# A change to a kernel

A Trainium2 kernel in raw Bass. Each change is traced through the code before it is run; then its result is given, and at the end why.

## The inputs

From the reference program:

~~~python
kernel_name = 'mk_xattn_seq_d1_seqx_r8_e6c2ed'
_drawn_inputs = setup_inputs
def setup_inputs(seed: int=0):
    np.random.seed(seed)
    _w = jnp.asarray
    def _rec_inputs():
        import jax
        import jax.numpy as jnp
        _rk = jax.random.key(seed)
        x = -0.0002928 + 1 * jax.random.normal(jax.random.fold_in(_rk, 1), (16, 100, 128), jnp.float32)
        _lenS = 100 - jax.random.randint(jax.random.fold_in(_rk, 7), (16,), 0, max(1, 100 // 4) + 1, jnp.int32)
        _lenS2 = 1444 - jax.random.randint(jax.random.fold_in(_rk, 8), (16,), 0, max(1, 1444 // 4) + 1, jnp.int32)
        _ctx_1024P = jax.random.normal(jax.random.fold_in(_rk, 11), (16, 16, 128), jnp.float32)
        _ctx_1024c = jax.random.dirichlet(jax.random.fold_in(_rk, 511), 0.3 * jnp.ones((16,), jnp.float32), (16, 1444))
        _ctx_1024t = jnp.einsum('bsk,bkd->bsd', _ctx_1024c, _ctx_1024P)
        _ctx_1024t = _ctx_1024t * jax.lax.rsqrt(jnp.mean(jnp.square(_ctx_1024t)) + 1e-12) * 0.953939
        ctx_1024 = -1.39393e-06 + 0.999914 * (_ctx_1024t + 0.3 * jax.random.normal(jax.random.fold_in(_rk, 611), (16, 1444, 128), jnp.float32))
        return (x, ctx_1024)
    x, ctx_1024 = _rec_inputs()
    def _L0_xattn_setup():
        import jax, jax.numpy as jnp
        import numpy as np
        B, L, D_E = (2, 256, 128)
        H, D_Q = (16, 64)
        EPS = 1e-05
        key = jax.random.key(seed)
        ks = jax.random.split(key, 12)
        s_in = 1.0 / np.sqrt(D_E)
        s_mid = 1.0 / np.sqrt(H * D_Q)
        return {'pre_q': jax.random.normal(ks[0], (B, L, D_E), jnp.float32), 'pre_k': jax.random.normal(ks[1], (B, L, D_E), jnp.float32), 'Wq': jax.random.normal(ks[2], (D_E, H * D_Q), jnp.float32) * s_in, 'bq': jnp.zeros((H * D_Q,), jnp.float32), 'Wk': jax.random.normal(ks[3], (D_E, H * D_Q), jnp.float32) * s_in, 'bk': jnp.zeros((H * D_Q,), jnp.float32), 'Wv': jax.random.normal(ks[4], (D_E, H * D_Q), jnp.float32) * s_in, 'bv': jnp.zeros((H * D_Q,), jnp.float32), 'Wo': jax.random.normal(ks[5], (H * D_Q, D_E), jnp.float32) * s_mid, 'bo': jnp.zeros((D_E,), jnp.float32), 'gamma': jnp.ones((D_E,), jnp.float32), 'beta': jnp.zeros((D_E,), jnp.float32)}
    _L0_xattn_all = _L0_xattn_setup()
    _L0_xattn_in = {k: v for k, v in _L0_xattn_all.items() if k in ('Wq', 'bq', 'Wk', 'bk', 'Wv', 'bv', 'Wo', 'bo', 'gamma', 'beta')}
    del _L0_xattn_all
    return {'x': x, 'ctx_1024': ctx_1024, 'L0_xattn_Wq': _L0_xattn_in['Wq'], 'L0_xattn_bq': _L0_xattn_in['bq'], 'L0_xattn_Wk': _L0_xattn_in['Wk'], 'L0_xattn_bk': _L0_xattn_in['bk'], 'L0_xattn_Wv': _L0_xattn_in['Wv'], 'L0_xattn_bv': _L0_xattn_in['bv'], 'L0_xattn_Wo': _L0_xattn_in['Wo'], 'L0_xattn_bo': _L0_xattn_in['bo'], 'L0_xattn_gamma': _L0_xattn_in['gamma'], 'L0_xattn_beta': _L0_xattn_in['beta']}
def setup_inputs(seed=0):
    import zlib
    import numpy as np
    out = dict(_drawn_inputs(seed))
    spreads = {'L0_xattn_bq': (0.0, 0.417),
     'L0_xattn_bk': (0.0, 0.8),
     'L0_xattn_bv': (0.0, 0.1),
     'L0_xattn_bo': (0.0, 0.1),
     'L0_xattn_gamma': (1.0, 0.2),
     'L0_xattn_beta': (0.0, 0.1)}
    factors = {}
    for name, (base, spread) in spreads.items():
        noise = np.random.default_rng([zlib.crc32(name.encode()), seed]).standard_normal(out[name].shape)
        drawn = base * np.exp(spread * noise) if base else spread * noise
        out[name] = jnp.asarray(drawn.astype(out[name].dtype))
    for name, factor in factors.items():
        out[name] = (out[name] * factor).astype(out[name].dtype)
    return out
~~~

## The kernel

This version passes the check below. Parts that the changes do not touch are left out, as marked.

~~~python
from contextlib import ExitStack
import concourse.bass as bass
from concourse import mybir
ALU = mybir.AluOpType
ACT = mybir.ActivationFunctionType
AX = mybir.AxisListType
F32 = mybir.dt.float32
F32R = mybir.dt.float32r
F16 = mybir.dt.float16
P = 128
HEAD_DIM = 64
EPS = 1e-5
RMAX = bass.bass_isa.ReduceOp.max
C_RANGE = 2.0 ** 14
P_RANGE = 2.0 ** 14
C_LEAST = 1e-30
UNROLL = 2
def cross_attention_kernel(nc, x, ctx_in, Wq, bq, Wk, bk, Wv, bv, Wo, bo, gamma, beta, out):
    B, QL, D = x.shape
    KL = ctx_in.shape[1]
    H = Wq.shape[1] // HEAD_DIM
    D_H = H * HEAD_DIM
    PAIRS = H // 2
    ROWS = H * QL
    KT = -(-KL // P)
    KTAIL = KL - (KT - 1) * P
    assert 3 * KTAIL <= P
    NBLK = -(-ROWS // P)
    ROW0 = [min(P * j, ROWS - P) for j in range(NBLK)]
    NEW_ROWS = [P] * (NBLK - 1) + [ROWS - P * (NBLK - 1)]
    KEYW = 482
    KEYCUT = [0, KEYW, KL - KEYW]
    TWICE = 3 * KEYW - KL
    LAG = 4
    LOADS = 6
    TG = 4
    NT = KT // TG
    HG = 4
    NG = H // HG
    SLOTS = UNROLL * NBLK
    TURNS = B // UNROLL
    CT_AT = 0
    FIN_AT = LAG
    G_AT = FIN_AT + NG
    ROWS_AT = G_AT
    NORM_AT = ROWS_AT + 2
    CMAX_AT = FIN_AT
    SCALE_AT = CMAX_AT + NT + 1
    CHI_AT = SCALE_AT + 1
    LOAD_AT = FIN_AT
    STORE_AT = NBLK - 1
    with ExitStack() as es:
        def sb(name, shape, dt=F32):
            return es.enter_context(nc.sbuf_tensor(name, shape, dt))
        def sem(name):
            return es.enter_context(nc.semaphore(name))
        ident = sb("ident", [P, P])
        w_t = [sb(f"w_t{i}", [P, PAIRS, P]) for i in range(3)]
        wo_sb = sb("wo_sb", [P, PAIRS, P])
        gb_raw = sb("gb_raw", [P, H])
        bv_sb = sb("bv_sb", [P, PAIRS])
        bv_wide = sb("bv_wide", [P, PAIRS, P])
        rows_sb = sb("rows_sb", [1, 3, P])
        ones_row = sb("ones_row", [1, P])
        table = sb("table", [P, 1])
        ones_pp = sb("ones_pp", [P, P])
        x_sb = sb("x_sb", [QL, B, D])
        xT = sb("xT", [P, B, QL])
        a_sb = sb("a_sb", [P, H, P])
        m_sb = sb("m_sb", [P, H, P])
        gb_sb = sb("gb_sb", [P, H])
        rows_b = sb("rows_b", [P, 3, P])
        c_raw = sb("c_raw", [P, 2, KT, D])
        c_hl = sb("c_hl", [P, 2, KT, 2 * D], F16)
        c_tail = sb("c_tail", [P, 2, D], F16)
        c_max = sb("c_max", [P, 4])
        c_scaled = sb("c_scaled", [P, KT * D])
# ... lines 78 to 82 left out
        g_raw = sb("g_raw", [P, H, QL])
# ... lines 84 to 108 left out
        ps = es.enter_context(nc.psum_tensor("ps", [P, 8, 512], F32))
        O_BANK, JOB_BANK = 6, 7
        s_w = [[sem(f"w_loaded{i}_{half}") for half in range(2)] for i in range(3)]
        s_small = sem("small_loaded")
        s_x = [sem(f"x_loaded{i}") for i in range(2)]
# ... lines 114 to 119 left out
        s_part = sem("hi_part_ready")
        s_am = sem("context_group_max")
        s_cm = sem("context_partition_max")
        s_ca = sem("context_max")
        s_us = sem("unscale_ready")
        s_al = sem("alpha_ready")
        s_chi = sem("context_hi_ready")
        s_cs = sem("context_scaled")
        s_cl = sem("context_lo_steps")
        s_fill = sem("prologue_bank_filled")
        s_evd = sem("prologue_bank_emptied_by_vector")
        s_eva = sem("prologue_bank_emptied_by_scalar")
        s_xres = sem("residual_ready")
        s_bq = sem("bq_loaded")
        s_bvl = sem("bv_loaded")
        s_wb = sem("wk_times_bq")
        s_gb = sem("gb_ready")
        s_g0 = sem("first_queries_split")
        s_chl = sem("context_split")
# ... lines 139 to 154 left out
        s_gj = sem("queries_projected")
        s_gv = sem("queries_copied")
        s_fin = sem("output_projected")
        s_z = sem("residual_added")
# ... lines 159 to 167 left out
        XG = 4
        J_X = 4
        J_A = J_X + 1
        J_C = J_A + NG
        J_G = J_C + NT
        J_V = J_G + NG
        J_X1 = J_V + 2
        J_M = J_X1 + 1
        J_R = J_M + NG
        J_X2 = J_R + 1
        N_PRO = J_X2 + B // XG - 2
        ONCE = {0: J_V, 1: J_V + 1, CT_AT + NT: J_X1, NBLK - 1: J_R, NBLK + CT_AT + NT: J_X2, 2 * NBLK - 1: J_X2 + 1}
        ONCE.update({FIN_AT + g: J_M + g for g in range(NG)})
        N_SMALL = 4
        BY_SCALAR = [1, 3, J_A + 1, J_A + 3, J_V, J_V + 1, J_M, J_M + 1, J_R]
        BY_VECTOR = [k for k in range(N_PRO) if k not in BY_SCALAR]
        WARM_UP = 12
        def job_bank(k):
            return ps[:, k % 8 if k < J_V else O_BANK if k < J_X1 else JOB_BANK, :]
        SCALE = float(HEAD_DIM) ** -0.5
        def every_other(g):
            first = g // 2 * 2 * HG + g % 2
            return slice(first, first + 2 * HG - 1, 2)
        def context_landed(b, par):
            return 16 * LOADS * (b // UNROLL + 1) if isinstance(b, int) else 8 * LOADS * (b - par) + 16 * LOADS
        def exists(k, slot, first, last):
            return (slot >= k or not first) and (slot - k < SLOTS or not last)
        def places(last):
            return range(SLOTS + (LAG if last else 0))
        def halves(t, slot):
            return 16 * (t * SLOTS // 2 + slot // 2 + 1) if isinstance(t, int) else 8 * SLOTS * t + 16 * (slot // 2 + 1)
        def batch_of(t, slot):
            return t * UNROLL + slot // NBLK
        def buffer_of(slot):
            j = slot % NBLK
            return j if j < 4 else (j - 4) % 3
        def previous(t, slot):
            return (t, slot) if slot >= 0 else (t - 1, slot + SLOTS)
        def emptied(eng, k):
            if k in BY_VECTOR:
                eng.wait_ge(s_evd, BY_VECTOR.index(k) + 1)
            else:
                eng.wait_ge(s_eva, BY_SCALAR.index(k) + 1)
        def wait_apart(eng, counter, value):
            eng.wait_ge(counter, value)
            if not isinstance(value, int):
                eng.sem_inc(s_idle, 1)
        block = es.enter_context(nc.Block())
        def turns(eng, step):
            step(0, True, False)
            with eng.Fori(1, TURNS - 1) as t:
                step(t, False, False)
            step(TURNS - 1, False, True)
        @block.sync
        def _(sp):
# ... lines 223 to 248 left out
            def transpose_parts(n, slot, parts, out, s_ready, s_done, has_older):
                par = slot % 2
                for counter in s_ready:
                    wait_apart(sp, counter, n + 1)
                if has_older:
                    wait_apart(sp, s_pv, n - 1)
                sp.dma_start_transpose(out[:, par, :, :], parts[:, par, 0:out.shape[2] * P]).then_inc(s_done[par], 16)
            def step(t, first, last):
                b_next = [t * UNROLL + u + UNROLL if first or last else sp.snap(t * UNROLL + u + UNROLL)
                          for u in range(UNROLL)]
                b_done = [t * UNROLL + u - 1 if first or last else sp.snap(t * UNROLL + u - 1)
                          for u in range(UNROLL)]
                for slot in places(last):
                    n, j, u = t * SLOTS + slot, slot % NBLK, slot // NBLK
                    b = t * UNROLL + u
                    if exists(2, slot, first, last):
                        transpose_parts(n - 2, (slot - 2) % SLOTS, p_lo, pt_lo, (s_lo, s_pt), s_tl, not first or slot > 3)
                    if exists(1, slot, first, last):
                        transpose_parts(n - 1, (slot - 1) % SLOTS, p_hi, pt_hi, (s_hi,), s_th, not first or slot > 2)
                    if LOAD_AT <= j < LOAD_AT + NT and slot < SLOTS and not last:
                        if j == LOAD_AT:
                            wait_apart(sp, s_chl, b + 1)
                            if first and u == 0:
                                sp.wait_ge(s_fill, J_C + NT)
                            else:
                                wait_apart(sp, s_ctj, NT * b)
                        load_context(b_next[u], u, j - LOAD_AT)
                    if j == STORE_AT and slot < SLOTS and not (first and u == 0):
                        wait_apart(sp, s_y, b + 1)
                        sp.dma_start(out[bass.ds(b_done[u], 1), :, :].rearrange("o q d -> q o d"),
                                     y[:, (u + 1) % 2:(u + 1) % 2 + 1, :]).then_inc(s_out[(u + 1) % 2], 16)
# ... lines 280 to 282 left out
            sp.wait_ge(s_out[0], 16 * TURNS)
            sp.wait_ge(s_out[1], 16 * (TURNS + 1))
        @block.tensor
        def _(pe):
            def take(k):
                if k == J_V:
                    emptied(pe, J_G + 2)
                elif k == J_X1:
                    pe.wait_ge(s_cts, NT)
                elif k == J_R:
                    pe.wait_ge(s_gv, NG)
                elif k == J_X2:
                    pe.wait_ge(s_cts, 2 * NT)
                elif k == J_X2 + 1:
                    pe.wait_ge(s_gv, 2 * NG)
                elif k >= 8:
                    emptied(pe, k - 1 if k > J_V else k - 8)
                return job_bank(k)
            def half_rows(h):
                return slice(HEAD_DIM * (h % 2), HEAD_DIM * (h % 2) + HEAD_DIM)
            def transpose_context(bank, par, g):
                for c in range(TG):
                    mm = pe.transpose(bank[:, c * P:(c + 1) * P], c_raw[:, par, TG * g + c, :], ident[:, :])
                return mm
            def project_queries(bank, b, g):
                for c in range(HG):
                    mm = pe.matmul(bank[:, c * QL:(c + 1) * QL], a_sb[:, HG * g + c, :],
                                   xT[:, bass.ds(b, 1), :].rearrange("p o q -> p (o q)"), start=True, stop=True)
                return mm
            def project_out(bank, par, heads):
                for h in heads:
                    mm = pe.matmul(bank[0:QL, 0:P], o_t[:, par, h * QL:(h + 1) * QL], m_sb[:, h, :],
                                   start=(h == 0), stop=(h == H - 1), skip_group_check=True)
                return mm
            def transpose_weights(i, half, k):
                bank = take(k)
                pe.wait_ge(s_w[i][half], 16)
                for c in range(4):
                    col = (4 * half + c) * P
                    mm = pe.transpose(bank[:, c * P:(c + 1) * P], w_raw[i][:, col:col + P], ident[:, :])
                mm.then_inc(s_fill, 1)
            def transpose_x(g, k):
                bank = take(k)
                for c in range(XG):
                    mm = pe.transpose(bank[:, c * QL:(c + 1) * QL], x_sb[:, XG * g + c, :], ident[0:QL, 0:QL])
                mm.then_inc(s_fill, 1)
            def head_products(lhs, rhs, g, k):
                bank = take(k)
                for c, h in enumerate(range(H)[every_other(g)]):
                    mm = pe.matmul(bank[:, c * P:(c + 1) * P], lhs[half_rows(h), h // 2, :],
                                   rhs[half_rows(h), h // 2, :], start=True, stop=True)
                mm.then_inc(s_fill, 1)
            pe.wait_ge(s_ident, 1)
            for _ in range(WARM_UP):
                pe.transpose(ps[:, JOB_BANK, 0:P], ident[:, :], ident[:, :])
            for half in range(2):
                for i in range(2):
                    transpose_weights(i, half, 2 * half + i)
            pe.wait_ge(s_x[0], 16)
            transpose_x(0, J_X)
            for k in range(J_X):
# ... lines 344 to 408 left out
            def heads_ready(slot):
                rows = [min(P * (s - LAG - NBLK), ROWS) for s in (slot - 1, slot)]
                return range(rows[0] // QL if slot > NBLK + ROWS_AT + 1 else 0, rows[1] // QL)
            def step(t, first, last):
                for slot in places(last):
                    n, j, u = t * SLOTS + slot, slot % NBLK, slot // NBLK
                    b = t * UNROLL + u
                    if exists(0, slot, first, last):
                        if j == 0 and not (first and u == 0):
                            pe.wait_ge(s_cts, NT * b)
                        if first and slot == 1:
                            for k in (J_C + 2, J_G, J_G + 1):
                                emptied(pe, k)
                        g = (ROW0[j] + P - 1) // (HG * QL)
                        if first and slot == 0:
                            pe.wait_ge(s_g0, 1)
                        elif j == 0 or g > (ROW0[j - 1] + P - 1) // (HG * QL):
                            pe.wait_ge(s_gs, NG * b + g)
                        scores(n, slot, not first or slot > 1)
                    if first and slot == LAG:
                        emptied(pe, J_X1 - 1)
                    if exists(LAG, slot, first, last):
                        weigh(n - LAG, *previous(t, slot - LAG), first and slot == LAG)
                    if last and slot > NBLK + ROWS_AT:
                        if slot == NBLK + ROWS_AT + 1:
                            pe.wait_ge(s_z, B - 1)
                        project_out(ps[:, JOB_BANK, :], u_last, heads_ready(slot))
                    if slot >= SLOTS:
                        continue
                    if first and slot in ONCE:
                        once(ONCE[slot])
                    bank = ps[:, JOB_BANK, :]
                    ahead, behind = not (last and u == UNROLL - 1), not (first and u == 0)
                    if CT_AT <= j < CT_AT + NT and ahead:
                        if j == CT_AT:
                            emptied(pe, J_G + 3 if first and u == 0 else J_R if first else N_PRO - 1)
                            if behind:
                                pe.wait_ge(s_gv, NG * b)
                            pe.wait_ge(s_c[(u + 1) % 2], 16 * LOADS * (t + 1 + u))
                        else:
                            pe.wait_ge(s_cts, NT * b + j - CT_AT)
                        transpose_context(bank, (u + 1) % 2, j - CT_AT).then_inc(s_ctj, 1)
                    elif FIN_AT <= j < G_AT and behind:
                        if j == FIN_AT:
                            if first:
                                for k in range(J_M, J_X2 + 1):
                                    emptied(pe, k)
                            if ahead:
                                pe.wait_ge(s_cts, NT * (b + 1))
                            pe.wait_ge(s_ot, NBLK * b)
                        mm = project_out(bank, (u + 1) % 2, range(HG * (j - FIN_AT), HG * (j - FIN_AT + 1)))
                        if j == G_AT - 1:
                            mm.then_inc(s_fin, 1)
                    elif G_AT <= j < G_AT + NG and ahead:
                        if j > G_AT:
                            pe.wait_ge(s_gv, NG * b + j - G_AT)
                        elif behind:
                            pe.wait_ge(s_z, b)
                        else:
                            emptied(pe, J_R - 1)
                        project_queries(bank, b + 1, j - G_AT).then_inc(s_gj, 1)
            pe.wait_ge(s_evd, BY_VECTOR.index(J_C + NT - 1) + 1)
            turns(pe, step)
            pe.wait_ge(s_ot, NBLK * B)
            project_out(ps[:, JOB_BANK, :], u_last, heads_ready(SLOTS + LAG)).then_inc(s_fin, 1)
        def empty_prologue(eng, jobs, s_done, copy, scaled):
            for k in jobs:
                eng.wait_ge(s_fill, k + 1)
                bank = job_bank(k)
                if k < J_X:
                    last = copy(w_t[k % 2][:, 4 * (k // 2):4 * (k // 2) + 4, :], split(bank, 4, P))
                elif k == J_X:
                    last = copy(xT[:, 0:XG, :], split(bank, XG, QL))
                elif k < J_C:
                    last = scaled(a_sb[:, every_other(k - J_A), :], split(bank, HG, P), SCALE)
                elif k < J_X1:
                    last = copy(w_t[2][:, 4 * (k - J_V):4 * (k - J_V) + 4, :], split(bank, 4, P))
                elif k == J_R:
                    last = copy(rows_b[:, :, :], split(bank, 3, P))
                elif J_M <= k < J_R:
                    last = scaled(m_sb[:, every_other(k - J_M), :], split(bank, HG, P), 1.0 / P_RANGE)
                else:
                    g = 1 if k == J_X1 else k - J_X2 + 2
                    last = copy(xT[:, XG * g:XG * g + XG, :], split(bank, XG, QL))
                last.then_inc(s_done, 1)
        def split(bank, n, w):
            return bank[:, 0:n * w].rearrange("p (n w) -> p n w", w=w)
        @block.vector
        def _(dve):
            def add_bias(g, bank):
                heads = slice(HG * g, HG * g + HG)
                return dve.tensor_tensor(g_raw[:, heads, :], split(bank, HG, QL),
                                         gb_sb[:, heads].unsqueeze(2).to_broadcast([P, HG, QL]), ALU.add)
            def context_t_lo(par, g, bank):
                a, e = TG * P * g, min(TG * P * (g + 1), KL)
                return dve.tensor_tensor(ct_lo[:, par, a:e], bank[:, 0:e - a], ct_hi[:, par, a:e].bitcast(F32),
                                         ALU.subtract)
            dve.memset(mhalf[:, :], -0.5)
            dve.memset(p_lo[:, :, KL + 2 * KTAIL:KT * P], 0.0)
            dve.memset(ones_row[:, :], 1.0).then_inc(s_const, 1)
            scaled = lambda o, i, by: dve.tensor_scalar(o, i, by, None, ALU.mult)
            def empty(*jobs):
                empty_prologue(dve, jobs, s_evd, dve.tensor_copy, scaled)
            def context_max(b, par, g):
                if g == 0:
                    dve.wait_ge(s_c[par], context_landed(b, par))
                dve.tensor_reduce(c_max[:, g:g + 1], c_raw[:, par, TG * g:TG * g + TG, :].rearrange("p t d -> p (t d)"),
                                  AX.X, ALU.max, apply_absolute_value=True).then_inc(s_am, 1)
                if g == NT - 1:
                    dve.wait_ge(s_am, NT * b + NT)
                    dve.tensor_reduce(c_max[:, NT:NT + 1], c_max[:, 0:NT], AX.X, ALU.max).then_inc(s_cm, 1)
            empty(0, 2)
            empty(J_X)
# ... lines 522 to 525 left out
            dve.wait_ge(s_wb, 1)
            dve.tensor_reduce(gb_raw[:, :], wk_bq.rearrange("p (h j) -> p h j", h=H), AX.X, ALU.add).then_inc(s_gb, 1)
            dve.wait_ge(s_gb, 1)
            dve.tensor_scalar(gb_sb[:, :], gb_raw[:, :], SCALE, None, ALU.mult).then_inc(s_gb, 1)
            for g in range(NT):
                dve.wait_ge(s_cth, g + 1)
                context_t_lo(0, g, job_bank(J_C + g)).then_inc(s_evd, 1)
            dve.wait_ge(s_gb, 2)
            def first_bias(g):
                dve.wait_ge(s_fill, J_G + g + 1)
                add_bias(g, job_bank(J_G + g)).then_inc(s_evd, 1)
            for g in range(NG):
                first_bias(g)
                if g == 1:
                    dve.wait_ge(s_part, 1)
                    dve.tensor_tensor(g_lo[:, 0, 0:HG * QL], g_raw[:, 0:HG, :].rearrange("p h q -> p (h q)"),
                                      g_hi[:, 0, 0:HG * QL].bitcast(F32), ALU.subtract).then_inc(s_g0, 1)
            context_max(0, 0, NT - 1)
            def row_max(n, slot):
                bank = 3 * (slot % 2)
                dve.wait_ge(s_sc, n + 1)
                dve.tensor_reduce(nmax[:, slot:slot + 1], ps[:, bank:bank + 3, 0:KEYW], AX.XY, ALU.max,
                                  negate=True).then_inc(s_nm, 1)
            def lo_part(n, t, slot, has_older):
                par = slot % 2
                dve.wait_ge(s_hi, n + 1)
                if has_older:
                    dve.wait_ge(s_tl[par], halves(t, slot) - 16)
                dve.scalar_tensor_tensor(out=p_lo[:, par, 0:KL], in0=p32[:, buffer_of(slot), :], scalar=rinv[:, slot:slot + 1],
                                         in1=p_hi[:, par, 0:KL], op0=ALU.mult, op1=ALU.subtract).then_inc(s_lo, 1)
            def row_inverse(n, slot):
                dve.wait_ge(s_exp, 2 * n + 2)
                dve.tensor_scalar(rsum[:, slot:slot + 1], psums[:, slot, 0:1], psums[:, slot, 1:2], 1.0 / P_RANGE,
                                  ALU.add, ALU.mult).then_inc(s_rs, 1)
                dve.wait_ge(s_rs, n + 1)
                dve.reciprocal(rinv[:, slot:slot + 1], rsum[:, slot:slot + 1]).then_inc(s_ri, 1)
            def context_scale(b, par):
                dve.wait_ge(s_ca, b + 1)
                if not isinstance(b, int) or b > 1:
                    dve.wait_ge(s_ot, NBLK * (b - 1))
                dve.tensor_scalar(unscale[:, par:par + 1], c_top[:, :], C_LEAST, 1.0 / C_RANGE, ALU.max,
                                  ALU.mult).then_inc(s_us, 1)
                dve.wait_ge(s_us, b + 1)
                dve.reciprocal(alpha[:, par:par + 1], unscale[:, par:par + 1]).then_inc(s_al, 1)
            def take_context(b, par, g):
                dve.wait_ge(s_cth, NT * b + g + 1)
                context_t_lo(par, g, ps[:, JOB_BANK, :]).then_inc(s_cts, 1)
            def take_queries(b, g):
                dve.wait_ge(s_gj, NG * (b - 1) + g + 1)
                if g == 0:
                    dve.wait_ge(s_gs, NG * b - 1)
                add_bias(g, ps[:, JOB_BANK, :]).then_inc(s_gv, 1)
            def take_rows(b, par, has_older):
                dve.wait_ge(s_fin, b + 1)
                dve.wait_ge(s_xres, 2 if has_older else 1)
                if has_older:
                    dve.wait_ge(s_y, b)
                dve.tensor_tensor(z[:, par:par + 1, :], ps[0:QL, JOB_BANK, 0:D].unsqueeze(1), x_sb[:, bass.ds(b, 1), :],
                                  ALU.add).then_inc(s_z, 1)
                dve.wait_ge(s_z, b + 1)
                dve.bn_stats(stats[:, par, :], z[:, par, :]).then_inc(s_st, 1)
                wait_apart(dve, s_st, b + 1)
                dve.bn_aggr(mv[:, par, :], stats[:, par, :]).then_inc(s_ag, 1)
            def norm_rows(b, par):
                dve.wait_ge(s_rd, b + 1)
                dve.tensor_scalar(zn[:, par, :], z[:, par, :], mv[:, par, 0:1], rstd[:, par:par + 1], ALU.subtract,
                                  ALU.mult).then_inc(s_zn, 1)
            def step(t, first, last):
                for slot in places(last):
                    n, j, u = t * SLOTS + slot, slot % NBLK, slot // NBLK
                    b = t * UNROLL + u
                    ahead = slot < SLOTS and not (last and u == UNROLL - 1)
                    if CT_AT < j <= CT_AT + NT and ahead:
                        take_context(b + 1, (u + 1) % 2, j - CT_AT - 1)
                    if exists(0, slot, first, last):
                        row_max(n, slot)
                    if first and slot == 0:
                        context_scale(0, 0)
                    if j == ROWS_AT and slot < SLOTS and not (first and u == 0):
                        take_rows(b - 1, (u + 1) % 2, not first)
                    if exists(1, slot, first, last):
                        row_inverse(n - 1, (slot - 1) % SLOTS)
                    if exists(2, slot, first, last):
                        lo_part(n - 2, *previous(t, slot - 2), not first or slot > 3)
                    if first and ONCE.get(slot) in BY_VECTOR:
                        empty(ONCE[slot])
                    if slot >= SLOTS:
                        continue
                    if CMAX_AT <= j < CMAX_AT + NT and ahead:
                        context_max(b + 1, (u + 1) % 2, j - CMAX_AT)
                    elif j == SCALE_AT and ahead:
                        context_scale(b + 1, (u + 1) % 2)
                    if G_AT <= j < G_AT + NG and ahead:
                        take_queries(b + 1, j - G_AT)
                    if j == NORM_AT and not (first and u == 0):
                        norm_rows(b - 1, (u + 1) % 2)
            turns(dve, step)
            take_rows(B - 1, (B - 1) % 2, True)
            norm_rows(B - 1, (B - 1) % 2)
        @block.scalar
        def _(act):
            for half in range(2):
                cols = slice(half * D_H // 2, (half + 1) * D_H // 2)
                act.dma_start(w_raw[1][:, cols], Wk[:, cols]).then_inc(s_w[1][half], 16)
            act.dma_start(bq_wide, bq.rearrange("(o d) -> o d", o=1).to_broadcast([P, D_H])).then_inc(s_bq, 16)
            act.wait_ge(s_ident, 1)
            act.activation(table[:, :], ident[:, 0:1], ACT.Exp)
            def context_t_hi(par, g, bank):
                a, e = TG * P * g, min(TG * P * (g + 1), KL)
                act.copy(ct_hi[:, par, a:e], bank[:, 0:e - a]).then_inc(s_cth, 1)
# ... lines 636 to 638 left out
            for g in range(NT):
                act.wait_ge(s_fill, J_C + g + 1)
                context_t_hi(0, g, job_bank(J_C + g))
            for g in range(NG):
                emptied(act, J_G + g)
                cols = slice(HG * QL * g, HG * QL * (g + 1))
                act.copy(g_hi[:, 0, cols], g_raw[:, HG * g:HG * g + HG, :].rearrange("p h q -> p (h q)")).then_inc(s_part, 1)
            def exponentials(n, slot, has_older):
                buf, bank = buffer_of(slot), 3 * (slot % 2)
# ... lines 648 to 665 left out
            def context_hi(b, par, g):
                if g == 0:
                    act.wait_ge(s_al, b + 1)
                    if not isinstance(b, int) or b > 1:
                        act.wait_ge(s_pv, NBLK * (b - 1))
                tiles = slice(TG * g, TG * g + TG)
                act.activation(c_hl[:, par, tiles, 0:D], c_raw[:, par, tiles, :], ACT.Copy,
                               scale=alpha[:, par:par + 1]).then_inc(s_chi, 1)
            def take_result(n, slot, b, has_older):
                act.wait_ge(s_pv, n + 1)
                j, par = slot % NBLK, slot // NBLK
                if j == 0 and has_older:
                    act.wait_ge(s_fin, b - 1)
                end, new = ROW0[j] + P, NEW_ROWS[j]
                act.activation(o_t[:, par, end - new:end], ps[:, O_BANK, 0:new], ACT.Copy,
                               scale=unscale[:, par:par + 1]).then_inc(s_ot, 1)
            def step(t, first, last):
                for slot in places(last):
                    n, j, u = t * SLOTS + slot, slot % NBLK, slot // NBLK
                    b, done = t * UNROLL + u, slot - LAG
                    ahead = slot < SLOTS and not (last and u == UNROLL - 1)
                    if exists(LAG, slot, first, last):
                        take_result(n - LAG, done % SLOTS, batch_of(t, done), not first)
                    filling = first and slot < LAG
                    if not filling and exists(0, slot, first, last):
                        exponentials(n, slot, not first or slot > 2)
                    if filling and ONCE.get(slot) in BY_SCALAR:
                        empty_prologue(act, (ONCE[slot],), s_eva, act.copy, scaled)
                    if CT_AT <= j < CT_AT + NT and ahead:
                        act.wait_ge(s_ctj, NT * b + j - CT_AT + 1)
                        context_t_hi((u + 1) % 2, j - CT_AT, ps[:, JOB_BANK, :])
                    if filling:
                        exponentials(n, slot, slot > 2)
                    if exists(1, slot, first, last):
                        hi_part(n - 1, *previous(t, slot - 1), not first or slot > 2)
                    if CHI_AT <= j < CHI_AT + NT and ahead:
                        context_hi(b + 1, (u + 1) % 2, j - CHI_AT)
                    if first and slot == 0:
                        for g in range(NT):
                            context_hi(0, 0, g)
                    if first and not filling and ONCE.get(slot) in BY_SCALAR:
                        empty_prologue(act, (ONCE[slot],), s_eva, act.copy, scaled)
            turns(act, step)
        @block.gpsimd
        def _(pool):
            pool.sem_inc(s_y, 1)
            pool.memset(ident[:, :], 0.0).then_inc(s_id0, 1)
            pool.wait_ge(s_id0, 1)
            pool.affine_select(out=ident[:, :], in_=ident[:, :], compare_op=ALU.not_equal, fill=1.0, base=0,
                               pattern=[[-1, P]], channel_multiplier=1).then_inc(s_ident, 1)
            pool.memset(c_raw[:, :, KT - 1, :], 0.0).then_inc(s_zero, 1)
            def split_parts(hi, lo, raw, count, s_done):
                pool.tensor_copy(hi, raw).then_inc(s_part, 1)
                wait_apart(pool, s_part, count)
                pool.tensor_tensor(lo, raw, hi.bitcast(F32), ALU.subtract).then_inc(s_done, 1)
            def context_top(b):
                wait_apart(pool, s_cm, b + 1)
                pool.partition_all_reduce(c_top[:, :], c_max[:, NT:NT + 1], P, RMAX).then_inc(s_ca, 1)
            def context_lo(b, par):
                wait_apart(pool, s_al, b + 1)
                flat = "p t d -> p (t d)"
                pool.tensor_scalar(c_scaled[:, :], c_raw[:, par, :, :].rearrange(flat), alpha[:, par:par + 1], 1.0,
                                   ALU.mult, ALU.mult).then_inc(s_cs, 1)
                wait_apart(pool, s_cs, b + 1)
                wait_apart(pool, s_chi, NT * b + NT)
                pool.tensor_tensor(c_hl[:, par, :, D:2 * D], c_scaled[:, :].rearrange("p (t d) -> p t d", d=D),
                                   c_hl[:, par, :, 0:D], ALU.subtract).then_inc(s_cl, 1)
                wait_apart(pool, s_cl, 2 * b + 1)
                pool.tensor_copy(c_tail[:, par, :], c_hl[:, par, KT - 1, D:2 * D]).then_inc(s_cl, 1)
                wait_apart(pool, s_cl, 2 * b + 2)
                pool.tensor_copy(c_tail[0:2 * KTAIL, par, :], c_hl[0:2 * KTAIL, par, KT - 1, 0:D]).then_inc(s_chl, 1)
            def split_queries(b, par, g):
                cols = slice(HG * QL * g, HG * QL * (g + 1))
                split_parts(g_hi[:, par, cols], g_lo[:, par, cols],
                            g_raw[:, HG * g:HG * g + HG, :].rearrange("p h q -> p (h q)"), NG * b + g + 1,
                            s_gs)
            def inverse_deviation(b, par):
                wait_apart(pool, s_ag, b + 1)
                pool.tensor_scalar(vpe[:, par:par + 1], mv[:, par, 1:2], EPS, None, ALU.add).then_inc(s_vp, 1)
                wait_apart(pool, s_vp, b + 1)
                pool.tensor_tensor(rstd[:, par:par + 1], vpe[:, par:par + 1], mhalf[:, :], ALU.pow).then_inc(s_rd, 1)
            def scale_rows(b, par, counted):
                wait_apart(pool, s_zn, b + 1)
                pool.tensor_tensor(zg[:, par, :], zn[:, par, :], rows_b[0:QL, 1, :], ALU.mult).then_inc(s_zg, 1)
                wait_apart(pool, s_zg, b + 1)
                if not isinstance(counted, int) or counted > 0:
                    wait_apart(pool, s_out[par], 16 * counted)
                pool.tensor_tensor(y[:, par, :], zg[:, par, :], rows_b[0:QL, 2, :], ALU.add).then_inc(s_y, 1)
            pool.wait_ge(s_bq, 16)
            for half in range(2):
                pool.wait_ge(s_w[1][half], 16)
            pool.tensor_tensor(wk_bq, w_raw[1], bq_wide, ALU.mult).then_inc(s_wb, 1)
            pool.wait_ge(s_bvl, 16)
            pool.tensor_copy(bv_wide[:, :, :],
                             bv_sb[:, :].unsqueeze(2).to_broadcast([P, PAIRS, P])).then_inc(s_bvw, 1)
            context_top(0)
            for g in range(1, NG):
                cols = slice(HG * QL * g, HG * QL * (g + 1))
                pool.wait_ge(s_part, g + 1)
                pool.tensor_tensor(g_lo[:, 0, cols], g_raw[:, HG * g:HG * g + HG, :].rearrange("p h q -> p (h q)"),
                                   g_hi[:, 0, cols].bitcast(F32),
                                   ALU.subtract).then_inc(s_gs, 1)
            context_lo(0, 0)
            def add_residual(a, e):
                pool.tensor_tensor(x_sb[:, a:e, :], x_sb[:, a:e, :], rows_b[0:QL, 0:1, :].to_broadcast([QL, e - a, D]),
                                   ALU.add).then_inc(s_xres, 1)
            def step(t, first, last):
                for u in range(UNROLL):
                    b, other = t * UNROLL + u, (u + 1) % 2
                    if not (last and u == UNROLL - 1):
                        context_top(b + 1)
                    if not (first and u == 0):
                        inverse_deviation(b - 1, other)
                    if not (last and u == UNROLL - 1):
                        for g in range(NG):
                            wait_apart(pool, s_gv, NG * b + g + 1)
                            split_queries(b + 1, other, g)
                    if not (first and u == 0):
                        scale_rows(b - 1, other, t)
                    if not (last and u == UNROLL - 1):
                        context_lo(b + 1, other)
                    if first and u == 0:
                        emptied(pool, J_R)
                        add_residual(0, XG)
                    elif first:
                        emptied(pool, N_PRO - 1)
                        add_residual(XG, B)
            turns(pool, step)
            inverse_deviation(B - 1, (B - 1) % 2)
            scale_rows(B - 1, (B - 1) % 2, TURNS)
_INS = ['x', 'ctx_1024', 'L0_xattn_Wq', 'L0_xattn_bq', 'L0_xattn_Wk', 'L0_xattn_bk', 'L0_xattn_Wv', 'L0_xattn_bv',
        'L0_xattn_Wo', 'L0_xattn_bo', 'L0_xattn_gamma', 'L0_xattn_beta']
_OUTS = [((16, 100, 128), 'float32')]
def kernel(**inputs):
    import numpy as _np
    import concourse.bacc as _bacc
    from concourse import mybir as _mybir
# ... lines 803 to 805 left out
    for name in _INS:
        a = _np.ascontiguousarray(inputs[name])
        arrays[f"in_{name}_dram"] = a
        args.append(nc.dram_tensor(f"in_{name}_dram", a.shape, _mybir.dt.from_np(a.dtype), kind="ExternalInput").ap())
    for i, (shape, dtype) in enumerate(_OUTS):
        dt = _mybir.dt.from_np(_np.dtype(dtype))
        args.append(nc.dram_tensor(f"out_{i}_dram", shape, dt, kind="ExternalOutput").ap())
# ... lines 813 to 817 left out
~~~

## The check

Each version is built for the chip and then run in the instruction-level simulator with its race detector on. The run must end, and the outputs must be finite and agree with the reference within bounds. A version can fail by a data race, a semaphore race, a deadlock, NaN or inf, wrong values, a read of memory that it has not written, or a refusal by the build. The simulator fills memory that was never written with NaN and refuses most reads of bytes that still belong to an earlier tile. The race detector takes semaphore waits and drains, with what follows from them, as order. Queue order serves between TensorE's matmuls and transposes, except in the row-tile case below; on another engine it does not order a compute instruction's write after an earlier compute instruction's read, whatever the distance. It also counts as data races, when nothing orders them, two engines on one PSUM bank and 32-partition quadrant, reads included; two matmuls from different row tiles of one tiling mode into one bank and quadrant; and two Pool instructions in which different Q7 cores both read or both write the same 16 partitions, the cores being counted from each operand's start partition. A wait on an engine's compute instruction covers its earlier compute instructions. Most reads of SBUF or PSUM bytes last written under another tensor's name are refused, padding included.

## Change 1, to the kernel above

~~~diff
--- before.py
+++ after.py
@@ -41,10 +41,10 @@
     TURNS = B // UNROLL
     CT_AT = 0
     FIN_AT = LAG
-    G_AT = FIN_AT + NG
-    ROWS_AT = G_AT
+    ROWS_AT = FIN_AT + NG
+    G_AT = ROWS_AT + 1
     NORM_AT = ROWS_AT + 2
-    CMAX_AT = FIN_AT
+    CMAX_AT = FIN_AT + 1
     SCALE_AT = CMAX_AT + NT + 1
     CHI_AT = SCALE_AT + 1
     LOAD_AT = FIN_AT
@@ -55,15 +55,25 @@
         def sem(name):
             return es.enter_context(nc.semaphore(name))
         ident = sb("ident", [P, P])
-        w_t = [sb(f"w_t{i}", [P, PAIRS, P]) for i in range(3)]
+        early_sb = sb("early_sb", [P, 4, PAIRS, P])
+        w_t = [early_sb[:, i] for i in range(3)]
+        bv_wide = early_sb[:, 3]
+        a16 = early_sb[:, 0:2].rearrange("p i c e -> p (i c e)").bitcast(F16).rearrange(
+            "p (h i d) -> p h i d", i=2, d=P)
+        x16 = early_sb[:, 2:4].rearrange("p i c e -> p (i c e)").bitcast(F16)[:, 0:2 * B * QL].rearrange(
+            "p (b i q) -> p b i q", i=2, q=QL)
         wo_sb = sb("wo_sb", [P, PAIRS, P])
         gb_raw = sb("gb_raw", [P, H])
         bv_sb = sb("bv_sb", [P, PAIRS])
-        bv_wide = sb("bv_wide", [P, PAIRS, P])
+        ax_parts = sb("ax_parts", [P, 2, NG])
+        ax_max = sb("ax_max", [P, 2])
+        ax_top = sb("ax_top", [P, 2])
+        ax_un = sb("ax_un", [P, 2])
+        ax_scale = sb("ax_scale", [P, 2])
+        g_un = sb("g_un", [P, 1])
         rows_sb = sb("rows_sb", [1, 3, P])
         ones_row = sb("ones_row", [1, P])
         table = sb("table", [P, 1])
-        ones_pp = sb("ones_pp", [P, P])
         x_sb = sb("x_sb", [QL, B, D])
         xT = sb("xT", [P, B, QL])
         a_sb = sb("a_sb", [P, H, P])
@@ -126,6 +136,15 @@
         s_chi = sem("context_hi_ready")
         s_cs = sem("context_scaled")
         s_cl = sem("context_lo_steps")
+        s_axz = sem("ax_parts_zeroed")
+        s_ax = sem("ax_group_max")
+        s_axc = sem("ax_partition_max")
+        s_axa = sem("ax_max")
+        s_axu = sem("ax_unscale_ready")
+        s_axs = sem("ax_scale_ready")
+        s_16h = sem("ax_hi_ready")
+        s_16s = sem("ax_scaled")
+        s_16 = sem("ax_split")
         s_fill = sem("prologue_bank_filled")
         s_evd = sem("prologue_bank_emptied_by_vector")
         s_eva = sem("prologue_bank_emptied_by_scalar")
@@ -176,7 +195,7 @@
         J_R = J_M + NG
         J_X2 = J_R + 1
         N_PRO = J_X2 + B // XG - 2
-        ONCE = {0: J_V, 1: J_V + 1, CT_AT + NT: J_X1, NBLK - 1: J_R, NBLK + CT_AT + NT: J_X2, 2 * NBLK - 1: J_X2 + 1}
+        ONCE = {0: J_V, 1: J_V + 1, CT_AT + NT: J_X1, ROWS_AT: J_R, NBLK + CT_AT + NT: J_X2, NBLK + ROWS_AT: J_X2 + 1}
         ONCE.update({FIN_AT + g: J_M + g for g in range(NG)})
         N_SMALL = 4
         BY_SCALAR = [1, 3, J_A + 1, J_A + 3, J_V, J_V + 1, J_M, J_M + 1, J_R]
@@ -289,12 +308,10 @@
                     emptied(pe, J_G + 2)
                 elif k == J_X1:
                     pe.wait_ge(s_cts, NT)
-                elif k == J_R:
-                    pe.wait_ge(s_gv, NG)
                 elif k == J_X2:
                     pe.wait_ge(s_cts, 2 * NT)
                 elif k == J_X2 + 1:
-                    pe.wait_ge(s_gv, 2 * NG)
+                    pe.wait_ge(s_z, 1)
                 elif k >= 8:
                     emptied(pe, k - 1 if k > J_V else k - 8)
                 return job_bank(k)
@@ -308,6 +325,13 @@
                 for c in range(HG):
                     mm = pe.matmul(bank[:, c * QL:(c + 1) * QL], a_sb[:, HG * g + c, :],
                                    xT[:, bass.ds(b, 1), :].rearrange("p o q -> p (o q)"), start=True, stop=True)
+                return mm
+            def project_queries_16(bank, b, g):
+                for c in range(HG):
+                    for a_part, x_part in ((0, 0), (1, 0), (0, 1)):
+                        mm = pe.matmul(bank[:, c * QL:(c + 1) * QL], a16[:, HG * g + c, a_part, :],
+                                       x16[:, bass.ds(b, 1), x_part, :].rearrange("p o q -> p (o q)"),
+                                       start=(a_part + x_part == 0), stop=(x_part == 1))
                 return mm
             def project_out(bank, par, heads):
                 for h in heads:
@@ -441,14 +465,15 @@
                     ahead, behind = not (last and u == UNROLL - 1), not (first and u == 0)
                     if CT_AT <= j < CT_AT + NT and ahead:
                         if j == CT_AT:
-                            emptied(pe, J_G + 3 if first and u == 0 else J_R if first else N_PRO - 1)
+                            if first and u == 0:
+                                emptied(pe, J_G + 3)
                             if behind:
                                 pe.wait_ge(s_gv, NG * b)
                             pe.wait_ge(s_c[(u + 1) % 2], 16 * LOADS * (t + 1 + u))
                         else:
                             pe.wait_ge(s_cts, NT * b + j - CT_AT)
                         transpose_context(bank, (u + 1) % 2, j - CT_AT).then_inc(s_ctj, 1)
-                    elif FIN_AT <= j < G_AT and behind:
+                    elif FIN_AT <= j < ROWS_AT and behind:
                         if j == FIN_AT:
                             if first:
                                 for k in range(J_M, J_X2 + 1):
@@ -457,16 +482,22 @@
                                 pe.wait_ge(s_cts, NT * (b + 1))
                             pe.wait_ge(s_ot, NBLK * b)
                         mm = project_out(bank, (u + 1) % 2, range(HG * (j - FIN_AT), HG * (j - FIN_AT + 1)))
-                        if j == G_AT - 1:
+                        if j == ROWS_AT - 1:
                             mm.then_inc(s_fin, 1)
                     elif G_AT <= j < G_AT + NG and ahead:
                         if j > G_AT:
                             pe.wait_ge(s_gv, NG * b + j - G_AT)
-                        elif behind:
-                            pe.wait_ge(s_z, b)
                         else:
-                            emptied(pe, J_R - 1)
-                        project_queries(bank, b + 1, j - G_AT).then_inc(s_gj, 1)
+                            if behind:
+                                pe.wait_ge(s_z, b)
+                            if first:
+                                emptied(pe, ONCE[slot - 1])
+                        if first:
+                            project_queries(bank, b + 1, j - G_AT).then_inc(s_gj, 1)
+                        else:
+                            if j == G_AT:
+                                pe.wait_ge(s_16, 4)
+                            project_queries_16(bank, b + 1, j - G_AT).then_inc(s_gj, 1)
             pe.wait_ge(s_evd, BY_VECTOR.index(J_C + NT - 1) + 1)
             turns(pe, step)
             pe.wait_ge(s_ot, NBLK * B)
@@ -505,6 +536,7 @@
                                          ALU.subtract)
             dve.memset(mhalf[:, :], -0.5)
             dve.memset(p_lo[:, :, KL + 2 * KTAIL:KT * P], 0.0)
+            dve.memset(ax_parts[:, :, :], 0.0).then_inc(s_axz, 1)
             dve.memset(ones_row[:, :], 1.0).then_inc(s_const, 1)
             scaled = lambda o, i, by: dve.tensor_scalar(o, i, by, None, ALU.mult)
             def empty(*jobs):
@@ -570,11 +602,38 @@
             def take_context(b, par, g):
                 dve.wait_ge(s_cth, NT * b + g + 1)
                 context_t_lo(par, g, ps[:, JOB_BANK, :]).then_inc(s_cts, 1)
-            def take_queries(b, g):
+            def take_queries(b, g, in_parts):
                 dve.wait_ge(s_gj, NG * (b - 1) + g + 1)
                 if g == 0:
                     dve.wait_ge(s_gs, NG * b - 1)
-                add_bias(g, ps[:, JOB_BANK, :]).then_inc(s_gv, 1)
+                if in_parts:
+                    heads = slice(HG * g, HG * g + HG)
+                    done = dve.scalar_tensor_tensor(
+                        out=g_raw[:, heads, :], in0=split(ps[:, JOB_BANK, :], HG, QL), scalar=g_un[:, 0:1],
+                        in1=gb_sb[:, heads].unsqueeze(2).to_broadcast([P, HG, QL]), op0=ALU.mult, op1=ALU.add)
+                else:
+                    done = add_bias(g, ps[:, JOB_BANK, :])
+                done.then_inc(s_gv, 1)
+            def parts_max(g):
+                if g < NG:
+                    data, out = a_sb[:, HG * g:HG * g + HG, :], ax_parts[:, 0, g:g + 1]
+                    for k in range(J_A, J_C):
+                        emptied(dve, k)
+                else:
+                    data, out = x_sb[:, XG * (g - NG):XG * (g - NG) + XG, :], ax_parts[0:QL, 1, g - NG:g - NG + 1]
+                    dve.wait_ge(s_x[1], 16)
+                    dve.wait_ge(s_axz, 1)
+                dve.tensor_reduce(out, data.rearrange("p i d -> p (i d)"), AX.X, ALU.max,
+                                  apply_absolute_value=True).then_inc(s_ax, 1)
+                if g == 2 * NG - 1:
+                    dve.wait_ge(s_ax, 2 * NG)
+                    dve.tensor_reduce(ax_max[:, :], ax_parts[:, :, :], AX.X, ALU.max).then_inc(s_axc, 1)
+            def parts_scale():
+                dve.wait_ge(s_axa, 1)
+                dve.tensor_scalar(ax_un[:, :], ax_top[:, :], C_LEAST, 1.0 / C_RANGE, ALU.max, ALU.mult).then_inc(s_axu, 1)
+                dve.wait_ge(s_axu, 1)
+                dve.tensor_tensor(g_un[:, :], ax_un[:, 0:1], ax_un[:, 1:2], ALU.mult).then_inc(s_axs, 1)
+                dve.reciprocal(ax_scale[:, :], ax_un[:, :]).then_inc(s_axs, 1)
             def take_rows(b, par, has_older):
                 dve.wait_ge(s_fin, b + 1)
                 dve.wait_ge(s_xres, 2 if has_older else 1)
@@ -609,6 +668,10 @@
                         lo_part(n - 2, *previous(t, slot - 2), not first or slot > 3)
                     if first and ONCE.get(slot) in BY_VECTOR:
                         empty(ONCE[slot])
+                    if first and FIN_AT < slot <= FIN_AT + 2 * NG:
+                        parts_max(slot - FIN_AT - 1)
+                    elif first and slot == FIN_AT + 2 * NG + 2:
+                        parts_scale()
                     if slot >= SLOTS:
                         continue
                     if CMAX_AT <= j < CMAX_AT + NT and ahead:
@@ -616,7 +679,7 @@
                     elif j == SCALE_AT and ahead:
                         context_scale(b + 1, (u + 1) % 2)
                     if G_AT <= j < G_AT + NG and ahead:
-                        take_queries(b + 1, j - G_AT)
+                        take_queries(b + 1, j - G_AT, not first)
                     if j == NORM_AT and not (first and u == 0):
                         norm_rows(b - 1, (u + 1) % 2)
             turns(dve, step)
@@ -703,6 +766,16 @@
                     if first and slot == 0:
                         for g in range(NT):
                             context_hi(0, 0, g)
+                    if first and NBLK + NT <= slot < NBLK + NT + NG:
+                        g = slot - NBLK - NT
+                        act.wait_ge(s_axs, 2)
+                        act.activation(a16[:, HG * g:HG * g + HG, 0, :], a_sb[:, HG * g:HG * g + HG, :], ACT.Copy,
+                                       scale=ax_scale[:, 0:1]).then_inc(s_16h, 1)
+                    elif first and slot >= SLOTS - B // XG:
+                        g = slot - SLOTS + B // XG
+                        emptied(act, N_PRO - 1)
+                        act.activation(x16[:, XG * g:XG * g + XG, 0, :], xT[:, XG * g:XG * g + XG, :], ACT.Copy,
+                                       scale=ax_scale[:, 1:2]).then_inc(s_16h, 1)
                     if first and not filling and ONCE.get(slot) in BY_SCALAR:
                         empty_prologue(act, (ONCE[slot],), s_eva, act.copy, scaled)
             turns(act, step)
@@ -769,20 +842,34 @@
             def add_residual(a, e):
                 pool.tensor_tensor(x_sb[:, a:e, :], x_sb[:, a:e, :], rows_b[0:QL, 0:1, :].to_broadcast([QL, e - a, D]),
                                    ALU.add).then_inc(s_xres, 1)
+            def leave_lo(i, raw, parts, scale):
+                n, w = raw.shape[1], raw.shape[2]
+                scaled = c_scaled[:, 0:n * w].rearrange("p (n w) -> p n w", w=w)
+                if i:
+                    pool.wait_ge(s_16, i)
+                pool.tensor_scalar(scaled, raw, scale, 1.0, ALU.mult, ALU.mult).then_inc(s_16s, 1)
+                pool.wait_ge(s_16s, i + 1)
+                pool.tensor_tensor(parts[:, :, 1, :], scaled, parts[:, :, 0, :], ALU.subtract).then_inc(s_16, 1)
             def step(t, first, last):
                 for u in range(UNROLL):
                     b, other = t * UNROLL + u, (u + 1) % 2
+                    if first and u == 1:
+                        pool.wait_ge(s_axc, 1)
+                        pool.partition_all_reduce(ax_top[:, :], ax_max[:, :], P, RMAX).then_inc(s_axa, 1)
                     if not (last and u == UNROLL - 1):
                         context_top(b + 1)
                     if not (first and u == 0):
                         inverse_deviation(b - 1, other)
                     if not (last and u == UNROLL - 1):
-                        for g in range(NG):
+                        for g in range(2):
                             wait_apart(pool, s_gv, NG * b + g + 1)
                             split_queries(b + 1, other, g)
                     if not (first and u == 0):
                         scale_rows(b - 1, other, t)
                     if not (last and u == UNROLL - 1):
+                        for g in range(2, NG):
+                            wait_apart(pool, s_gv, NG * b + g + 1)
+                            split_queries(b + 1, other, g)
                         context_lo(b + 1, other)
                     if first and u == 0:
                         emptied(pool, J_R)
@@ -790,6 +877,12 @@
                     elif first:
                         emptied(pool, N_PRO - 1)
                         add_residual(XG, B)
+                        pool.wait_ge(s_16h, NG + B // XG)
+                        for i in range(2):
+                            heads, batches = slice(i * H // 2, (i + 1) * H // 2), slice(i * B // 2, (i + 1) * B // 2)
+                            leave_lo(2 * i, a_sb[:, heads, :], a16[:, heads], ax_scale[:, 0:1])
+                            leave_lo(2 * i + 1, xT[:, batches, :], x16[:, batches], ax_scale[:, 1:2])
+                        pool.wait_ge(s_16, 4)
             turns(pool, step)
             inverse_deviation(B - 1, (B - 1) % 2)
             scale_rows(B - 1, (B - 1) % 2, TURNS)
~~~

### Trace

1. The hunks in order.
   - Constants: ROWS_AT stays 8. G_AT goes 8→9, CMAX_AT 4→5, SCALE_AT 8→9, CHI_AT 9→10.
   - Buffers: `early_sb` holds `w_t[0..2]` and `bv_wide`. `a16` and `x16` are F16 views over the same bytes. Small `ax_*` and `g_un` tensors are new, and `ones_pp` goes.
   - Nine semaphores are added.
   - ONCE: J_R moves from slot 12 to slot 8, and J_X2+1 from slot 25 to slot 21.
   - TensorE: `take` conditions, `project_queries_16`, JOB_BANK waits.
   - Vector: `parts_max`, `parts_scale`, and the scaled `take_queries`.
   - Scalar: the F16 hi parts.
   - Pool: split order, all-reduce, and `leave_lo`.

2. Numbers. NBLK=13, SLOTS=26, TURNS=8, NT=3, NG=4, XG=4. J_A=5, J_C=9, J_G=12, J_V=16, J_X1=18, J_M=19, J_R=23, J_X2=24, N_PRO=26. ONCE = {0:16, 1:17, 3:18, 4..7:19..22, 8:23, 16:24, 21:25}, with no key twice. G covers j=9..12 and CHI covers 10..12, so both end inside the 13 slots.

3. View shapes. `early_sb[:, 0:2]` is 2·8·128 = 2048 fp32, or 4096 halves, equal to 16·2·128 for `a16`. `x16` takes 2·16·100 = 3200 of 4096 halves. All views carry the name `early_sb`. Whether `bitcast` to a half-size dtype doubles the last dimension is a builder matter the printed lines do not prove. `ones_pp` has no write in any printed memset, and a surviving use would need one. SBUF shrinks by roughly 0.4 KiB.

4. JOB_BANK in turn 0. Jobs 19..22 run in slots 4..7. Job 23 at slot 8 now falls to `emptied(pe, k - 1)`, job 22. Slot 9 waits `emptied(pe, ONCE[slot - 1])`, job 23, before projecting. Slot 13 waits `s_gv` ≥ 4. Slot 16's job 24 waits `s_cts` ≥ 6. Slot 17 waits jobs 19..24 emptied. Slots 17..20 project out. Job 25 at slot 21 waits `s_z` ≥ 1. Slot 22 waits `s_z` ≥ 1 and job 25. Every handover of the bank has its wait.

5. Removed waits. The old `J_R`/`N_PRO - 1` wait at CT_AT is gone. At slot 13 `s_gv` ≥ 4 follows PE's own wait for job 23 at slot 9. At turn 1, `s_gv` ≥ 8 follows the wait for job 25 at slot 22. Inside the loop, s_gv continues to carry the order. On the last turn, slots above 21 wait `s_z` ≥ 15 as before.

6. Does slot 21 deadlock? PE's job 25 needs `s_z`=1 from Vector `take_rows(0)` at slot 21. That needs `s_fin`=1 (PE slot 20) and `s_xres`=1 from Pool. Pool's `add_residual(0, XG)` needs `context_lo(1)`, whose inputs are `s_al` (Vector slot 9) and `s_chi` ≥ 6 (Scalar slot 12), plus job 23. All lie behind slot 13. Vector empties 25 later in the same slot. There is no cycle.

7. Does `add_residual` race the new reads of `x_sb`? `parts_max(4)` reads x batches 0..3 at slot 9, and Pool overwrites them. In slot 9 Vector issues `parts_max(4)` before `context_scale(1)`, and Pool's `context_lo(1)` waits `s_al` ≥ 2 from the latter. A wait on an engine's compute instruction covers earlier compute instructions of that engine. Batches 4..15 are overwritten only after `emptied(pool, N_PRO - 1)`, Vector slot 21, past slot 12. So the maxima also see x without the residual.

8. `ax_parts`. The memset precedes the writes to column 0, and those have no `s_axz` wait. Vector's own `dve.wait_ge(s_gb, 1)` is met by a later Vector reduce, so it covers the memset. The x rows write 100 partitions and the other 28 hold zero. `a_sb` reads wait jobs 5..8. Batch group 0 of x was loaded before job 4, which Vector emptied, and the rest wait `s_x[1]`. The final reduce waits `s_ax` ≥ 8.

9. Scale chain. Vector slot 14 waits `s_axa`. Pool gives it right after `add_residual(0, XG)` and before `context_top(2)`. Pool needs nothing from Vector past slot 12 for that, so there is only a stall. `ax_un` is waited through `s_axu`. The two `s_axs` increments come from one engine and the only wait value is 2, their total. `g_un` is read by Vector from turn 1. The order runs `s_axs` → Scalar `s_16h` → Pool `s_16` → PE `pe.wait_ge(s_16, 4)` → `s_gj` → Vector.

10. Overwriting the early weights. Scalar writes `a16` hi at slots 16..19. `w_t[0]` and `w_t[1]` were last read by jobs 5..8, whose fills precede `s_axs`. `a_sb` written by Vector and Scalar is covered by the same chain. `x16` is written at slots 22..25 after `emptied(act, N_PRO - 1)`, which stands behind job 25 on PE. That is later than jobs 19..22 (the `w_t[2]` readers by their number) and job 23 (`bv_wide`). `once` is partly left out, so the exact operands of those jobs are not printed, though all jobs precede job 25. `xT` is complete by job 25.

11. `leave_lo`. Pool waits `s_16h` ≥ 8 = 4+4. Step i waits `s_16` ≥ i, then `s_16s` ≥ i+1. `c_scaled[:, 0:1024]` fits in 1536 columns, and for x 8·100 = 800. `context_lo(2)`'s last read of `c_scaled` was waited through `s_cl`. The next `context_lo(3)` write follows `pool.wait_ge(s_16, 4)`. All operands start at partition 0, so the cores match.

12. Pool order. `s_gs` still counts 4b+g. `scale_rows(b-1)` now stands before splits 2 and 3. It needs `s_zn` from `norm_rows` at slot 10, which needs `s_rd`, issued by Pool earlier, and query group 1 of the same slot. Vector waits `s_gs` only for g=0, against 4(b+1)-1, all from the previous batch. PE's waits for the next batch's queries come at its j=0, 3, 6 and 9, one per query group. No cycle appears. In turn 0, `rows_b` is ordered by `emptied(pool, J_R)`. For batch 2, splits and `context_lo(2)` precede `leave_lo`, so PE in turn 1 is fed before j=9.

13. Context timing. Max of b+1 runs at j=5..7, scale at 9, hi at 10..12. `s_ca` comes from `context_top(b+1)`, needing only `s_cm` at j=7. Reloading that `c_raw` half waits `s_chl`, which stands behind max, scale and hi. The shift keeps its order.

14. Matmul arithmetic. Each head has three F16 matmuls, hi·hi with `start`, lo·hi, hi·lo with `stop`. The groups run one after another, so a later `start` clears only bits of finished groups. Scaled values are at most 2^14, inside F16. The dropped lo·lo term is near 2^-22 of the product. Vector multiplies by `ax_un` product and adds the bias. `a_sb` already holds SCALE. PE and Vector switch on the same `first`, so batches 1 and 2 use fp32 and 3..15 use F16. The new Vector instruction has one PSUM tensor input, which the Trainium skill's PSUM page permits.

15. Weighing. No race, deadlock or value fault was found. The riskiest new access is the residual write to `x_sb` beside `parts_max(4)`, closed by `dve.wait_ge(s_ca, b + 1)`'s instructions raising `s_al`, awaited in `context_lo(1)`. What remains open is the builder: the widening `bitcast` and more dynamic operands on PE. The forecast is a pass.

Verdict before the run: it passes the check (chance of passing: 83 in 100).

### Result

The version passed the check.

## Why change 1 passed

A near version deadlocked:

~~~text
DeadlockException: Deadlock detected!
simulate(): machine quiescent with 56 timeline(s) still parked — deadlock:
  core 0 I-1145: parked on SemWait { wait: SyncWait { sync_type: semaphore, id: 126, ant_name: Some("prologue_bank_emptied_by_vector"), wait_mode: sem_ge_imm, wait_value: Some(13), wait_reg: None }, receive_overhead_ns: 29 }
  core 0 I-5437: parked on SemWait { wait: SyncWait { sync_type: semaphore, id: 138, ant_name: Some("scores_ready"), wait_mode: sem_ge_imm, wait_value: Some(6), wait_reg: None }, receive_overhead_ns: 7 }
~~~

From that version to this one (the hunks that bear on the fault; 11 others are left out):

~~~diff
--- before.py
+++ after.py
@@ -40,10 +40,10 @@
     SLOTS = UNROLL * NBLK
     TURNS = B // UNROLL
-    CT_AT = 1
+    CT_AT = 0
     FIN_AT = LAG
     ROWS_AT = FIN_AT + NG
     G_AT = ROWS_AT + 1
     NORM_AT = ROWS_AT + 2
-    CMAX_AT = FIN_AT
+    CMAX_AT = FIN_AT + 1
     SCALE_AT = CMAX_AT + NT + 1
     CHI_AT = SCALE_AT + 1
~~~

The place that breaks most easily is the prologue-job table `ONCE`. Its first literal gives J_X1 (job 18) the key `CT_AT + NT`. Then `ONCE.update({FIN_AT + g: J_M + g for g in range(NG)})` writes keys 4 to 7.

In this version `CT_AT = 0` puts job 18 at slot 3, so all ten keys differ and every job runs.

The near version has `CT_AT = 1`. Key 1 + 3 = 4 is then overwritten by J_M (job 19), and job 18 disappears from all engines. At slot 4 the TensorE asks for job 19's bank through `emptied(pe, k - 1 if k > J_V else k - 8)`, which means job 18. That job stands at index 12 of `BY_VECTOR`, so the wait is `s_evd` ≥ 13. This is the value of I-1145, `prologue_bank_emptied_by_vector`. `scores(4)` has been issued by then and `scores(5)` never is, so I-5437, parked on `scores_ready` ≥ 6, is likely a consumer of slot 5.

The rule comes from the code: a later dict entry replaces an equal key, and nothing else empties job 18.

The reused bytes are held by other lines: `act.wait_ge(s_axs, 2)` and `emptied(act, N_PRO - 1)` before the scalar writes, and `pe.wait_ge(s_16, 4)` before the F16 reads.

On a chip. No chip run of this version is shown, and a pass in the simulator leaves that open.

The trace in hindsight. The forecast was right. Step 2 decided it by listing the `ONCE` keys and finding "no key twice". Step 4 then gave each handover of JOB_BANK its wait, and steps 6 to 10 closed the moved jobs and the reused bytes. 

Step 3 left open whether `bitcast` to F16 widens the last dimension, and whether `ones_pp` has a surviving use. The pass settles both for the builder and simulator. Step 10 took the operands of jobs 19 to 23 by their numbers, since `once` is partly left out. The pass agrees with that reading. No step tried how little slack the keys have: with `CT_AT` one higher, job 18 is lost.

To carry over. When a change moves slot constants that serve as keys of a job table built from a literal and an `update`, list all keys with numbers. Confirm that each job whose completion a later wait counts still has a slot.
